# A change to a kernel

A Trainium2 kernel in raw Bass. Each change is traced through the code before it is run; then its result is given, and at the end why.

## The inputs

From the reference program:

~~~python
kernel_name = 'mk_decoder_postln_d1_seqx_r4_81aeb2'
~~~

The reference program's inputs, by name, type and shape:

~~~text
x: float32 [8, 112, 256]
ctx_1024: float32 [8, 375, 256]
mask_1x1xSxS2_ik0: int32 [1, 1, 112, 375]
L0_attn_w_qkv: float32 [256, 3072]
L0_attn_w_out: float32 [1024, 256]
L0_attn_b_out: float32 [256]
L0_xattn_Wq: float32 [256, 256]
L0_xattn_bq: float32 [256]
L0_xattn_Wk: float32 [256, 256]
L0_xattn_bk: float32 [256]
L0_xattn_Wv: float32 [256, 256]
L0_xattn_bv: float32 [256]
L0_xattn_Wo: float32 [256, 256]
L0_xattn_bo: float32 [256]
L0_ffn_up: float32 [8, 512, 256]
L0_ffn_gate: float32 [8, 512, 256]
L0_ffn_down: float32 [8, 256, 512]
L0_ffn_router: float32 [8, 256]
L0_ffn_w_up_s: float32 [512, 256]
L0_ffn_w_gate_s: float32 [512, 256]
L0_ffn_w_down_s: float32 [256, 512]
~~~

## The kernel

This version passes the check below. Parts that the changes do not touch are left out, as marked.

~~~python
from contextlib import ExitStack
import concourse.bass as bass
from concourse import mybir
dt = mybir.dt
F32, F32R, BF16, I32, U32 = dt.float32, dt.float32r, dt.bfloat16, dt.int32, dt.uint32
ALU = mybir.AluOpType
ACT = mybir.ActivationFunctionType
AX = mybir.AxisListType
B, S, C = 8, 112, 256
KC = C // 128
H = 16
D1 = 64
INNER = H * D1
G1 = 4
S2 = 375
KT = 3
SK = S2 // KT
D2 = C // H
VP = 32
E, HID = 8, 512
HT = HID // 128
T = B * S
TILE = 128
ROUTED_TILES = (T - E) // TILE + E
EPS = 1e-5
MASKED = 1e30
STRIPS = 4
GROUPS = H // STRIPS
SLOTS = B * GROUPS
RING = 2 * STRIPS
FEWEST_TILES = -(-T // TILE)
EXTRA_TILES = ROUTED_TILES - FEWEST_TILES
PAIRS = B // 2
NT = T // TILE
S_PAIR = 2 * S
WARM = 3
def build(nc, a, out):
    ctx = ExitStack()
    with ctx:
        def sb(name, shape, d=F32):
            return ctx.enter_context(nc.sbuf_tensor(name, shape, d))
        def sem(name):
            return ctx.enter_context(nc.semaphore(name))
        def sems(name, n):
            return [sem(f"{name}_{j}") for j in range(n)]
        bank = [ctx.enter_context(nc.psum_tensor(f"bank{j}", [128, 512], F32)) for j in range(8)]
        slots_x = nc.dram_tensor("slots_x", (ROUTED_TILES * TILE, C), F32, kind="Internal").ap()
        slots_s = nc.dram_tensor("slots_s", (ROUTED_TILES * TILE, C + 1), F32, kind="Internal").ap()
        ident = sb("ident", [128, 128])
        minus_half = sb("minus_half", [128, 1])
        xres = sb("xres", [128, NT, C])
        x2T = sb("x2T", [128, KC, T])
        wx = sb("wx", [128, 4, KC, C])
        cols = sb("cols", [128, 2, KC])
        rows = sb("rows", [128, 3, C])
        ybuf = sb("ybuf", [128, 2, C])
        stats = sb("stats", [128, 2, 6])
# ... lines 58 to 63 left out
        dns = sb("dns", [128, HT, C])
        blank = sb("blank", [128, C + 1])
        ids = sb("ids", [128, 2], U32)
        UG, DN = KC * 2 * HID, HT * C
        ARENA = E * (UG + DN)
        arena = sb("arena", [128, ARENA])
        top = [0]
        def carve(n):
            top[0] += n
            assert top[0] <= ARENA
            return arena[:, top[0] - n:top[0]]
# ... lines 75 to 77 left out
        v1 = [carve(INNER)[0:S] for _ in range(2)]
        qT = [carve(8 * S_PAIR).rearrange("p (k n) -> p k n", k=8) for _ in range(2)]
        kT = [carve(8 * S_PAIR).rearrange("p (k n) -> p k n", k=8) for _ in range(2)]
        oT1 = carve(8 * T).rearrange("p (k n) -> p k n", k=8)
        by_expert = arena[:, :].rearrange("p (e n) -> p e n", e=E)
        ug = by_expert[:, :, 0:UG].rearrange("p e (k n) -> p e k n", k=KC)
        dn = by_expert[:, :, UG:UG + DN].rearrange("p e (k n) -> p e k n", k=HT)
        nm1 = sb("nm1", [S, H])
        rs1 = sb("rs1", [S, H])
        rc1 = sb("rc1", [S, H])
        mid = sb("mid", [128, 1, 2 * KC * S2])
        ctxT = mid[:, 0, :].rearrange("p (b k n) -> p b k n", b=2, k=KC)
        kT2 = sb("kT2", [128, 2, KC, S2])
        qz = sb("qz", [128, 2, KC, 2, 2, S])
        v2_all = sb("v2", [128, 2 * KT * H * VP])
        v2 = v2_all[0:SK, :].rearrange("p (b k h d) -> p b k h d", b=2, k=KT, h=H)
        qscale = sb("qscale", [128, 2, S_PAIR])
        parity = sb("parity", [128, 2])
        x1T = sb("x1T", [128, KC, T])
        p2_all = sb("p2", [128, RING * S2])
        p2 = [p2_all[0:S, j * S2:(j + 1) * S2] for j in range(RING)]
        pT_all = sb("pT2", [128, RING * KT * S])
        pT2 = pT_all[:, :].rearrange("p (r t n) -> p r t n", r=RING, t=KT)
        nm2 = nm1[0:S, :]
        oT2 = sb("oT2", [128, 4, S])
        o2 = sb("o2", [S, C])
        rc2 = rc1[0:S, :]
        on2T = x1T
        mask_i = sb("mask_i", [S, S2], I32)
        mask0 = sb("mask0", [S, S2])
        allm = sb("allm", [S, 1])
        anym = sb("anym", [S, 1])
        anyw = oT2[0:S, :, :].rearrange("p k n -> p (k n)")[:, 0:128]
        bias = mask0
        p1 = [p2_all[0:S, j * G1 * S:(j + 1) * G1 * S].rearrange("p (k n) -> p k n", k=G1) for j in range(4)]
        pT1 = [pT_all[0:S, j * G1 * S:(j + 1) * G1 * S].rearrange("p (k n) -> p k n", k=G1) for j in range(4)]
        SH = 4 * TILE
# ... lines 115 to 143 left out
        hrT = spent[:, 2 * C:2 * C + HID].rearrange("p (k n) -> p k n", k=HT)
        gr = p2_all[:, 2 * C:2 * C + HID]
        zr = p2_all[:, 0:C]
        shared_r = p2_all[:, 4 * C:5 * C + 1]
        fin = [p2_all[:, j * C:(j + 1) * C] for j in (6, 7)]
        ysh = v2_all[:, 0:NT * (C + 1)].rearrange("p (b n) -> p b n", b=NT)
        mv3 = used[:, 640:642]
        st3 = used[:, 704:710]
# ... lines 152 to 159 left out
        zeroed = sem("zeroed")
        qk_pe, qk_sb, v1_pe, v1_sb = sem("qk_pe"), sem("qk_sb"), sem("v1_pe"), sem("v1_sb")
        scores1 = sems("scores1", 4)
        max1, norm1, turn1, pt1 = sem("max1"), sem("norm1"), sem("turn1"), sem("pt1")
        exp1 = sems("exp1", 4)
        rcp1 = sem("rcp1")
        pv1 = sems("pv1", 2)
        ot1 = sems("ot1", 2)
        wout1 = sem("wout1")
        xb1 = sem("xb1")
        y1, st1, ag1, ve1, rstd1, x1_done = (sem(n) for n in ("y1", "st1", "ag1", "ve1", "rstd1", "x1_done"))
        ctx_loaded = sems("ctx_loaded", 2)
        prep = sem("prep")
        q_any = sem("q_any")
        v2_ones = sem("v2_ones")
        xb2 = sem("xb2")
        x1t_pe, x1t_sb, q_pe, q_sb = (sem(n) for n in ("x1t_pe", "x1t_sb", "q_pe", "q_sb"))
        k_pe, k_sb, v_pe, v_sb = sem("k_pe"), sem("k_sb"), sem("v_pe"), sem("v_sb")
        scores2, max2, exp2, turn2 = sem("scores2"), sem("max2"), sem("exp2"), sem("turn2")
        pt2_act, pt2_dve = sem("pt2_act"), sem("pt2_dve")
        pv2 = sem("pv2")
        ot2 = sem("ot2")
        on_pe, rc_done, on_sb, ont_pe, ont_sb = (sem(n) for n in ("on_pe", "rc_done", "on_sb", "ont_pe", "ont_sb"))
        wo_pe = sem("wo_pe")
        y2, st2, ag2, ve2, rstd2, x2_done = (sem(n) for n in ("y2", "st2", "ag2", "ve2", "rstd2", "x2_done"))
        x2t_pe, x2t_sb = sem("x2t_pe"), sem("x2t_sb")
        lgt_sb = sem("lgt_sb")
        s_logit, s_route, s_incl, s_eload = sem("s_logit"), sem("s_route"), sem("s_incl"), sem("s_eload")
        sh_gu, sh_g, sh_h, sh_y, sh_ysb = (sem(n) for n in ("sh_gu", "sh_g", "sh_h", "sh_y", "sh_ysb"))
        scattered, tokens, shared_out = sem("scattered"), sem("tokens"), sem("shared_out")
        xs_loaded, shared_in = sem("xs_loaded"), sem("shared_in")
        xst_pe, xst_sb, gu_pe, g_sb, h_sb, ht_pe, ht_sb, yr_pe = (
            sem(n) for n in ("xst_pe", "xst_sb", "gu_pe", "g_sb", "h_sb", "ht_pe", "ht_sb", "yr_pe"))
        sum3, ids_sb, stats3, aggr3, ve3s, rstd3, done3, stored = (
            sem(n) for n in ("sum3", "ids_sb", "stats3", "aggr3", "ve3s", "rstd3", "done3", "stored"))
        PE_S1, PE_J1, PE_T1, PE_U1, PE_W1 = bank[0:2], bank[2:4], bank[4], bank[5:7], bank[7]
        PE_S2, PE_V2, PE_M2 = bank[0:STRIPS], bank[5], bank[6]
        PE_T2 = (bank[4], bank[7], PE_S2[0], PE_S2[1])
        PE_L2 = PE_S2[2]
        def head1(g, n):
            return 2 * G1 * (g // 2) + 2 * n + g % 2
        ROUTE_ONEHOT, ROUTE_SLOTS, ROUTE_EXPERTS = 4, 13 + NT, 19 + NT
        def routed_tiles(eng):
            eng.wait_ge(s_route, ROUTE_EXPERTS)
            return eng.value_load(extra_i[0:1, 0:1], min_val=0, max_val=EXTRA_TILES) + FEWEST_TILES
        def width(grp):
            return min(SH, T - grp * SH)
        block = ctx.enter_context(nc.Block())
        @block.sync
        def _(sp):
# ... lines 210 to 218 left out
            for j, n in enumerate(("b_out", "bv", "bo")):
                sp.dma_start(rows[:, j, :], a[n].to_broadcast([128, C])).then_inc(w_loaded["small"], 16)
            sp.dma_start(mask_i[:], a["mask"]).then_inc(w_loaded["mask"], 16)
            sp.dma_start(cols[:, 0, :], a["bq"]).then_inc(w_loaded["small"], 16)
            sp.dma_start(cols[:, 1, :], a["bk"]).then_inc(w_loaded["small"], 16)
            sp.dma_start(routerT[:], a["router"]).then_inc(w_loaded["small"], 16)
            for j, n in enumerate(("wq", "wk", "wv", "wo")):
                sp.dma_start(wx[:, j], a[n]).then_inc(w_loaded["small"], 16)
            for p in range(2):
                sp.dma_start(ctxT[:, p], a["ctxT"][p]).then_inc(ctx_loaded[p], 16)
            sp.dma_start(ugs[:], a["ug"][E]).then_inc(w_loaded["shared"], 16)
            sp.dma_start(dns[:], a["dn"][E]).then_inc(w_loaded["shared"], 16)
            sp.wait_ge(consts, 3)
            for t in range(ROUTED_TILES):
                sp.dma_start(slots_x[t * TILE:(t + 1) * TILE, :], blank[:, 0:C]).then_inc(zeroed, 16)
            for t in range(ROUTED_TILES):
                sp.dma_start(slots_s[t * TILE:(t + 1) * TILE, :], blank[:]).then_inc(zeroed, 16)
            def load_ctx(b):
                sp.wait_ge(v_pe, (b - 2) * KT + KT)
                sp.dma_start(ctxT[:, b % 2], a["ctxT"][b]).then_inc(ctx_loaded[b % 2], 16)
            load_ctx(2)
            sp.wait_ge(wout1, NT)
# ... lines 241 to 245 left out
            def load_tile(t):
                sp.dma_start(xs, slots_x[bass.ds(t * TILE, TILE), :]).then_inc(xs_loaded, 16)
            def load_shared(t):
                sp.dma_start(shared_r, slots_s[bass.ds(t * TILE, TILE), :]).then_inc(shared_in, 16)
# ... lines 250 to 267 left out
            sp.wait_ge(stored, tiles * 16)
            sp.sem_inc(pause, 1)
        @block.gpsimd
        def _(g):
            g.memset(ident[:], 0.0).then_inc(consts, 1)
            g.memset(minus_half[:], -0.5).then_inc(consts, 1)
            g.memset(blank[:, 0:C], 0.0)
            g.iota(blank[:, C:C + 1], pattern=[[0, 1]], base=1 << 20, channel_multiplier=1,
                   allow_small_or_imprecise_dtypes=True).then_inc(consts, 1)
            g.wait_ge(consts, 3)
            g.affine_select(out=ident[:], in_=ident[:], compare_op=ALU.not_equal, fill=1.0, base=0,
                            pattern=[[-1, 128]], channel_multiplier=1).then_inc(consts, 1)
            g.wait_ge(consts, 4)
            g.memset(ones[:], 1.0).then_inc(consts, 1)
            g.memset(v2_all[:], 0.0).then_inc(v2_ones, 1)
            g.wait_ge(v2_ones, 1)
            g.memset(v2[:, :, :, :, D2:D2 + 1], 1.0).then_inc(v2_ones, 1)
            g.wait_ge(consts, 5)
            g.iota(steps7[:], pattern=[[TILE, 7]], base=0, channel_multiplier=0,
                   allow_small_or_imprecise_dtypes=True).then_inc(consts, 1)
            g.iota(eidx[:], pattern=[[1, E]], base=0, channel_multiplier=0,
                   allow_small_or_imprecise_dtypes=True).then_inc(consts, 1)
            g.iota(tiles_i[:], pattern=[[1, ROUTED_TILES]], base=0, channel_multiplier=0,
                   allow_small_or_imprecise_dtypes=True).then_inc(consts, 1)
            g.wait_ge(w_loaded["x"], 16)
            g.wait_ge(w_loaded["small"], 16 * 10)
            def root(p, done):
                g.tensor_tensor(rstd[:, p:p + 1], veps[:, p:p + 1], minus_half[:], ALU.pow).then_inc(done, 1)
            for t in range(NT):
                if t >= 2:
                    g.wait_ge(y1, t - 1)
                g.tensor_tensor(xb[:, t % 2], xres[:, t], rows[:, 0], ALU.add).then_inc(xb1, 1)
                if t >= 1:
                    g.wait_ge(ve1, t)
# ... lines 302 to 304 left out
            def add_bo(t):
                g.wait_ge(x1_done, t + 1)
                if t < 2:
                    g.wait_ge(y1, NT)
                else:
                    g.wait_ge(y2, t - 1)
                g.tensor_tensor(xb[:, t % 2], xres[:, t], rows[:, 2], ALU.add).then_inc(xb2, 1)
            add_bo(0)
            add_bo(1)
# ... lines 314 to 327 left out
            g.iota(ysh[:, :, C:C + 1], pattern=[[TILE, NT]], base=0, channel_multiplier=1,
                   allow_small_or_imprecise_dtypes=True).then_inc(tokens, 1)
            g.wait_ge(tokens, 1)
            for b in range(NT):
# ... lines 332 to 335 left out
            def root3(t, p):
                g.wait_ge(ve3s, t + 1)
                g.tensor_tensor(rs3[:, p:p + 1], ve3[:, p:p + 1], minus_half[:], ALU.pow).then_inc(rstd3, 1)
            def to_out(t, p):
                g.wait_ge(done3, t + 1)
                g.sem_inc(pause, 1)
                g.indirect_dma_start(flat, bass.IndirectOffsetOnAxis(ids[:, p:p + 1], 0), fin[p], None,
                                     bounds_check=T - 1, oob_is_err=False).then_inc(stored, 16)
# ... lines 344 to 349 left out
        def _(pe):
            def project_qk(n):
                i, u = n // 8, n % 8
                if i == 0:
                    if n == 0:
                        pe.wait_ge(xT_loaded[0], 16)
                    if n > 0:
                        pe.wait_ge(w_qk[u], 16)
                elif n == 8:
                    pe.wait_ge(xT_loaded[1], 16)
                if n in (8, 9) or n >= 8 and u in (4, 5) or n >= 16 and u in (0, 1):
                    pe.wait_ge(v1_sb, 2 * (n // 4) - 2 + n % 2 + 1)
                elif n >= 2:
                    pe.wait_ge(qk_sb, n - 1)
                J = PE_J1[n % 2]
                for m in range(2):
                    if n == 0:
                        pe.wait_ge((w_first, w_qk[0])[m], 16)
                    for k in range(KC):
                        mm = pe.matmul(J[:, m * S_PAIR:(m + 1) * S_PAIR], wqk[:, 2 * u + m, k, :], xT[:, i, k, :],
                                       start=(k == 0), stop=(k == KC - 1))
                mm.then_inc(qk_pe, 1)
# ... lines 372 to 400 left out
            def turn(g, b):
                if b == 0:
                    pe.wait_ge(consts, 4)
                pe.wait_ge(norm1, b * 4 + (g + 1))
                if b * 4 + g >= 1:
                    pe.wait_ge(pt1, b * 4 + g)
                for n in range(G1):
                    mm = pe.transpose(PE_T1[0:S, n * S:(n + 1) * S], p1[g][:, n, :], ident[0:S, 0:S])
                mm.then_inc(turn1, 1)
            def value1(pair, b):
# ... lines 411 to 415 left out
                for n in range(G1):
                    for g in (2 * pair, 2 * pair + 1):
                        h = head1(g, n)
                        col = (h // 2 % 4) * S
                        mm = pe.matmul(PE_U1[pair][64 * (h % 2):64 * (h % 2) + 64, col:col + S],
                                       v1[b % 2][:, h * D1:(h + 1) * D1], pT1[g][:, n, :], start=True, stop=True)
                mm.then_inc(pv1[pair], 1)
            def out1(t):
                pe.wait_ge(ot1[1], t + 2)
                pe.wait_ge(ot1[0], t + 2)
                if t == 0:
                    pe.wait_ge(w_loaded["out"], 16)
                    pe.wait_ge(prep, 7)
                else:
                    pe.wait_ge(y1, t)
                for k in range(8):
                    mm = pe.matmul(PE_W1[:, 0:C], oT1[:, k, t * TILE:(t + 1) * TILE], wout[:, k, :], start=(k == 0), stop=(k == 7))
                mm.then_inc(wout1, 1)
            def turn_x1(t, M=PE_M2):
                pe.wait_ge(x1_done, t + 1)
                for k in range(KC):
                    mm = pe.transpose(M[:, k * TILE:(k + 1) * TILE], xres[:, t, k * 128:(k + 1) * 128], ident[:])
                mm.then_inc(x1t_pe, 1)
            def project_q(i, M=PE_M2):
                pe.wait_ge(x1t_sb, 5 if i == 1 else min(-(-(i + 1) * S_PAIR // TILE), NT))
                for m in range(KC):
                    for k in range(KC):
                        mm = pe.matmul(M[:, m * S_PAIR:(m + 1) * S_PAIR], wx[:, 0, k, m * 128:(m + 1) * 128],
                                       x1T[:, k, i * S_PAIR:(i + 1) * S_PAIR], start=(k == 0), stop=(k == KC - 1))
                mm.then_inc(q_pe, 1)
            def project_k(m, b, M=PE_M2):
                if m == 0:
                    pe.wait_ge(ctx_loaded[b % 2], (b // 2 + 1) * 16)
                for k in range(KC):
                    mm = pe.matmul(M[:, 0:S2], wx[:, 1, k, m * 128:(m + 1) * 128], ctxT[:, b % 2, k, :],
                                   start=(k == 0), stop=(k == KC - 1))
                mm.then_inc(k_pe, 1)
            def project_v(t, b, M=PE_M2):
                for k in range(KC):
                    mm = pe.matmul(M[0:SK, 0:C], ctxT[:, b % 2, k, t * SK:(t + 1) * SK], wx[:, 2, k, :],
                                   start=(k == 0), stop=(k == KC - 1))
                mm.then_inc(v_pe, 1)
            def between1(b, c):
                J = PE_J1[c % 2]
                if b < B - 1 and c < 2:
                    project_v1(b + 1, c)
                elif b < B - 2:
                    project_qk(8 + 4 * b + c - 2)
                elif b == B - 2:
                    if c == 2:
                        pe.wait_ge(w_loaded["small"], 16 * 10)
                    if c < 4:
                        pe.wait_ge(v1_sb, 2 * B - 3 + c)
                        project_k(c - 2, 0, J)
                    else:
                        pe.wait_ge(k_sb, c - 3)
                        project_v(c - 4, 0, J)
                elif c < 2:
                    pe.wait_ge(v_sb, c + 1)
                    turn_x1(c, J)
                elif c == 2:
                    pe.wait_ge(x1t_sb, 1)
                    project_v(2, 0, J)
                elif c == 3:
                    project_q(0, J)
                elif c == 4:
                    pe.wait_ge(v_sb, KT)
                    project_k(0, 1, J)
                else:
                    pe.wait_ge(q_sb, 1)
                    project_k(1, 1, J)
            pe.wait_ge(consts, 3)
            for _ in range(WARM):
                pe.matmul(PE_M2[:, 0:C], blank[:, 0:128], blank[:, 0:C], start=True, stop=True)
            for n in range(8):
                project_qk(n)
            for c in range(2):
                project_v1(0, c)
            for b in range(B):
                score1(0, b)
                if b >= 2:
                    out1(b - 2)
                between1(b, 0)
                if b < 2:
                    between1(b, 1)
                score1(1, b)
                if b >= 2:
                    between1(b, 1)
                turn(0, b)
# ... lines 505 to 513 left out
                if b == 1:
                    pe.wait_ge(prep, 5)
                    pe.matmul(PE_W1[:, 0:S], anyw, ident[0:S, 0:S], start=True, stop=True).then_inc(q_any, 1)
            def score2(n):
                b, g = n // GROUPS, n % GROUPS
# ... lines 519 to 523 left out
                else:
                    pe.wait_ge(max2, n * STRIPS)
                if g == 0:
                    pe.wait_ge(q_sb, b // 2 + 1)
                    pe.wait_ge(k_sb, (b + 1) * KC)
                m, par = g // 2, g % 2
                for r in range(STRIPS):
                    rows_r = slice(32 * r, 32 * r + 32)
                    mm = pe.matmul(PE_S2[r][0:S, 0:S2], qz[rows_r, b // 2 % 2, m, par, b % 2, :], kT2[rows_r, b % 2, m, :],
                                   start=True, stop=True)
                mm.then_inc(scores2, 1)
            def turn2_(n, r):
                pe.wait_ge(exp2, n * STRIPS + r + 1)
                if n == 0 and r == 0:
                    pe.wait_ge(pt1, 4 * B)
                elif n == 0 and r == 1:
                    pe.wait_ge(y1, NT)
                elif r == 0:
                    pe.wait_ge(pt2_act, n * 3 - 2)
                elif r == 1:
                    pe.wait_ge(pt2_act, n * 3 - 1)
                elif n + 1 < SLOTS:
                    pe.wait_ge(max2, (n + 1) * STRIPS + r - 1)
                i = n * STRIPS + r
                for t in range(KT):
                    mm = pe.transpose(PE_T2[r][0:SK, t * S:(t + 1) * S], p2[i % RING][:, t * SK:(t + 1) * SK], ident[0:S, 0:S])
                mm.then_inc(turn2, 1)
            def value2(n):
                b, g = n // GROUPS, n % GROUPS
                pe.wait_ge(pt2_act, n * 3 + 3)
                pe.wait_ge(pt2_dve, n + 1)
                if g == 0:
                    pe.wait_ge(v_sb, b * KT + KT)
                    if b == 0:
                        pe.wait_ge(ot1[0], B)
                    else:
                        pe.wait_ge(ot2, b)
                for t in range(KT):
                    for r in range(STRIPS):
                        mm = pe.matmul(PE_V2[VP * r:VP * r + VP, g * S:(g + 1) * S], v2[:, b % 2, t, g * STRIPS + r, :],
                                       pT2[0:SK, (n * STRIPS + r) % RING, t, :], start=(t == 0), stop=(t == KT - 1))
                mm.then_inc(pv2, 1)
            def turn_o(b, M=PE_M2):
                pe.wait_ge(ot2, b + 1)
                for n in range(4):
                    mm = pe.transpose(M[0:S, n * 128:(n + 1) * 128], oT2[:, n, :], ident[:])
                mm.then_inc(on_pe, 1)
            def turn_on(b, M=PE_M2):
                pe.wait_ge(on_sb, b + 1)
                for k in range(KC):
                    mm = pe.transpose(M[:, k * S:(k + 1) * S], o2[:, k * 128:(k + 1) * 128], ident[0:S, 0:S])
                mm.then_inc(ont_pe, 1)
            def out2(t):
                pe.wait_ge(ont_sb, t + 2)
                for k in range(KC):
                    mm = pe.matmul(PE_M2[:, 0:C], on2T[:, k, t * TILE:(t + 1) * TILE], wx[:, 3, k, :], start=(k == 0), stop=(k == KC - 1))
                mm.then_inc(wo_pe, 1)
            def turn_x2(t, M=PE_L2):
                pe.wait_ge(x2_done, t + 1)
                for k in range(KC):
                    mm = pe.transpose(M[:, k * TILE:(k + 1) * TILE], xres[:, t, k * 128:(k + 1) * 128], ident[:])
                mm.then_inc(x2t_pe, 1)
            def between_first(g, place):
# ... lines 587 to 604 left out
            def between(n, place):
                b, g = n // GROUPS, n % GROUPS
                if place == 1:
                    pe.wait_ge(max2, n * STRIPS + 3)
                if b == 0:
                    between_first(g, place)
# ... lines 611 to 644 left out
            def lent_banks_back(n):
                b, g = n // GROUPS, n % GROUPS
                if n >= 2:
                    pe.wait_ge(pt2_act, (n - 1) * 3)
                    pe.wait_ge(pt2_dve, n - 1)
                if g == 1 and b >= 1:
                    pe.wait_ge(v_sb, b * KT + KT)
                if g == 2 and b >= 3:
                    pe.wait_ge(x2t_sb, b - 2)
                if g == 3 and b + 1 < B:
                    pe.wait_ge(v_sb, (b + 1) * KT + 1)
                if g == 0 and b >= 1:
                    pe.wait_ge(v_sb, b * KT + 2)
            for n in range(SLOTS):
                score2(n)
# ... lines 660 to 676 left out
            def logits_first():
                pe.wait_ge(x2t_sb, NT - 1)
                for k in range(KC):
                    for j in range(STRIPS):
                        n = len(range(j, NT - 1, STRIPS))
                        tokens = x2T[:, k, :].rearrange("p (t n) -> p t n", n=TILE)[:, j:NT - 1:STRIPS, :]
                        mm = pe.matmul(bank[0][32 * j:32 * j + 32, 0:n * TILE].rearrange("p (t n) -> p t n", n=TILE), routerT[:, k, :], tokens,
                                       start=(k == 0), stop=(k == KC - 1))
                mm.then_inc(s_logit, 1)
            def logits_rest():
                pe.wait_ge(x2t_sb, NT)
                j = (NT - 1) % STRIPS
                for k in range(KC):
                    mm = pe.matmul(bank[7][32 * j:32 * j + 32, 0:TILE], routerT[:, k, :], x2T[:, k, (NT - 1) * TILE:T],
                                   start=(k == 0), stop=(k == KC - 1))
                mm.then_inc(s_logit, 1)
            def turn_logits(half):
                pe.wait_ge(lgt_sb, half + 1)
                n = 32 * min(STRIPS, NT - half * STRIPS)
                mm = pe.transpose(bank[6][:, half * 128:half * 128 + n], lgT[0:n, half * TILE:(half + 1) * TILE], ident[0:n, 0:n])
                if half:
                    mm.then_inc(s_logit, 1)
            def shared(n, part, ks=range(KC)):
                if part == 0 and n >= 2 and ks[0] == 0:
                    pe.wait_ge(sh_h, n - 1)
                grp, m = n // HT, n % HT
                for k in ks:
                    mm = pe.matmul(bank[2 + 2 * (n % 2) + part][:, 0:width(grp)], ugs[:, k, part * HID + m * 128:part * HID + (m + 1) * 128],
                                   x2T[:, k, grp * SH:grp * SH + width(grp)], start=(k == 0), stop=(k == KC - 1))
                if k == KC - 1:
                    mm.then_inc(sh_gu, 1)
            def shared_down(grp):
                pe.wait_ge(sh_h, (grp + 1) * HT)
                for n in range(width(grp) // TILE):
                    t = grp * 4 + n
                    if t >= 2:
                        pe.wait_ge(sh_ysb, t - 1)
                    for m in range(HT):
                        mm = pe.matmul(bank[6 + t % 2][:, 0:C], hTs[:, m, n * TILE:(n + 1) * TILE], dns[:, m, :],
                                       start=(m == 0), stop=(m == HT - 1))
                    mm.then_inc(sh_y, 1)
# ... lines 718 to 739 left out
            pe.matmul(bank[1][:, NT * E:2 * NT * E], ones[:], onehot.rearrange("p b e -> p (b e)"),
                      start=True, stop=True).then_inc(s_incl, 1)
            shared(2, 1, range(1, 2))
            for n in (3, 4):
# ... lines 744 to 750 left out
            XB, GB, UB, HB, YB = bank[0], bank[2], bank[4], bank[1], bank[6]
            def head_tile(t, first):
                pe.wait_ge(xs_loaded, t * 16 + 16)
                if not first:
                    pe.wait_ge(xst_sb, t)
                for k in range(KC):
                    mm = pe.transpose(XB[:, k * 128:(k + 1) * 128], xs[:, k * 128:(k + 1) * 128], ident[:])
                mm.then_inc(xst_pe, 1)
            def gate(t, e, first):
                pe.wait_ge(xst_sb, t + 1)
                if not first:
                    pe.wait_ge(g_sb, t)
                for k in range(KC):
                    mm = pe.matmul(GB[:, :], xsT[:, k, :], arena[:, bass.ds(e[k], HID)], start=(k == 0), stop=(k == KC - 1))
                mm.then_inc(gu_pe, 1)
            def up(t, e):
                for k in range(KC):
                    mm = pe.matmul(UB[:, :], xsT[:, k, :], arena[:, bass.ds(e[KC + k], HID)], start=(k == 0), stop=(k == KC - 1))
                mm.then_inc(gu_pe, 1)
            def turn_h(t, first):
                pe.wait_ge(h_sb, t + 1)
                if not first:
                    pe.wait_ge(ht_sb, t)
                for m in range(HT):
                    mm = pe.transpose(HB[:, m * 128:(m + 1) * 128], hr[:, m * 128:(m + 1) * 128], ident[:])
                mm.then_inc(ht_pe, 1)
            def down(t, e, first):
                pe.wait_ge(ht_sb, t + 1)
                if first:
                    pe.wait_ge(sh_ysb, NT)
                else:
                    pe.wait_ge(sum3, t)
                for m in range(HT):
                    mm = pe.matmul(YB[:, 0:C], hrT[:, m, :], arena[:, bass.ds(e[m], C)], start=(m == 0), stop=(m == HT - 1))
                mm.then_inc(yr_pe, 1)
            def of_expert(t, offsets):
                e = pe.value_load(expert[0:1, bass.ds(t, 1)], min_val=0, max_val=E - 1)
                return [pe.snap(e * (UG + DN) + o) for o in offsets]
            def gates_ups(t):
                return of_expert(t, [part * HID + k * 2 * HID for part in range(2) for k in range(KC)])
            def downs(t):
                return of_expert(t, [UG + m * C for m in range(HT)])
            head_tile(0, True)
            e = gates_ups(0)
            shared(7, 0)
            shared(7, 1)
            pe.wait_ge(w_experts, 32 * E)
            pe.wait_ge(sh_h, 7)
            gate(0, e, True)
            shared_down(1)
            up(0, e)
            head_tile(1, False)
            def step(t, first, last):
                e = gates_ups(t + 1)
                gate(t + 1, e, False)
                d = downs(t)
                turn_h(t, first)
                up(t + 1, e)
                if not last:
                    head_tile(t + 2, False)
                down(t, d, first)
            step(0, True, False)
            with pe.Fori(1, tiles - 2) as t:
                step(t, False, False)
            step(tiles - 2, False, True)
            d = downs(tiles - 1)
            turn_h(tiles - 1, False)
            down(tiles - 1, d, False)
        @block.scalar
        def _(act):
            def evac_v(c, b):
                act.wait_ge(v1_pe, 2 * b + c + 1)
                if b >= 2:
                    act.wait_ge(pv1[1], b - 1)
                act.activation(v1[b % 2][:, 512 * c:512 * (c + 1)], PE_J1[c][0:S, :], ACT.Copy).then_inc(v1_sb, 1)
            def exps(g, b):
                act.wait_ge(max1, b * 4 + (g + 1))
                if b >= 1:
                    act.wait_ge(turn1, b * 4 + (g - 3))
                for n in range(G1):
                    h = G1 * g + n
                    e = act.activation(p1[g][:, n, :], PE_S1[g % 2][0:S, n * S:(n + 1) * S], ACT.Exp,
                                       bias=nm1[:, h:h + 1], accum_out=rs1[:, h:h + 1])
                e.then_inc(exp1[g], 1)
            def evac_o(half, b):
                act.wait_ge(pv1[half], b + 1)
                act.activation(oT1[:, 4 * half:4 * half + 4, b * S:(b + 1) * S],
                               PE_U1[half][:, 0:4 * S].rearrange("p (k n) -> p k n", k=4), ACT.Copy).then_inc(ot1[half], 1)
            def evac_k(m, b, J=PE_M2):
                act.wait_ge(k_pe, b * KC + (m + 1))
                act.activation(kT2[:, b % 2, m, :], J[:, 0:S2], ACT.Identity, bias=cols[:, 1, m:m + 1]).then_inc(k_sb, 1)
            def evac_x1(t, M=PE_M2):
                act.wait_ge(x1t_pe, t + 1)
                act.activation(x1T[:, :, t * TILE:(t + 1) * TILE], M[:, 0:KC * TILE].rearrange("p (k n) -> p k n", k=KC),
                               ACT.Copy).then_inc(x1t_sb, 1)
            def evac_on(b):
                act.wait_ge(ont_pe, b + 1)
                act.activation(on2T[:, :, b * S:(b + 1) * S], PE_M2[:, 0:KC * S].rearrange("p (k n) -> p k n", k=KC),
                               ACT.Copy).then_inc(ont_sb, 1)
            def evac_x2(t, M=PE_L2):
                act.wait_ge(x2t_pe, t + 1)
                act.activation(x2T[:, :, t * TILE:(t + 1) * TILE], M[:, 0:KC * TILE].rearrange("p (k n) -> p k n", k=KC),
                               ACT.Copy).then_inc(x2t_sb, 1)
# ... lines 854 to 871 left out
                        evac_k(m, 0, PE_J1[m])
                evac_o(0, b)
                if b == B - 1:
                    evac_k(0, 1, PE_J1[0])
                    evac_k(1, 1, PE_J1[1])
                evac_o(1, b)
            def exps2(n, r):
                i = n * STRIPS + r
                act.wait_ge(max2, i + 1)
                act.activation(p2[i % RING], p2[i % RING], ACT.Exp, bias=nm2[:, i % H:i % H + 1], scale=-1.0).then_inc(exp2, 1)
            def evac_pt(n, r):
                i = n * STRIPS + r
                act.wait_ge(turn2, i + 1)
                if n >= 2:
                    act.wait_ge(pv2, n - 1)
                act.activation(pT2[0:SK, i % RING], PE_T2[r][0:SK, 0:KT * S].rearrange("p (k n) -> p k n", k=KT),
                               ACT.Copy).then_inc(pt2_act, 1)
            def before_exps(n):
                b, g = n // GROUPS, n % GROUPS
                if b == 0 and g >= 2:
                    evac_x1(g + 2)
                if g == 1 and 1 <= b < B - 1:
                    evac_k(0, b + 1)
            def between(n, place):
                b, g = n // GROUPS, n % GROUPS
                if (g, place) == (0, 1) and b == 0:
                    evac_x1(2)
                if (g, place) == (1, 0) and b == 0:
                    evac_x1(3)
                if (g, place) == (1, 0) and 1 <= b < B - 1:
                    evac_k(1, b + 1)
# ... lines 903 to 926 left out
            def evac_logits():
                act.wait_ge(s_logit, 1)
                act.activation(lgT[:, 0:TILE], bank[0][:, 0:TILE], ACT.Copy)
                n = 32 * ((NT - 1) % STRIPS)
                act.activation(lgT[0:n, TILE:2 * TILE], bank[0][0:n, TILE:2 * TILE], ACT.Copy).then_inc(lgt_sb, 1)
            def shared_silu(n):
                act.wait_ge(sh_gu, 2 * n + 1)
                if n >= 1:
                    act.wait_ge(sh_h, n)
                act.activation(gs[:, 0:width(n // HT)], bank[2 + 2 * (n % 2)][:, 0:width(n // HT)], ACT.Silu).then_inc(sh_g, 1)
            evac_logits()
            evac_on(B - 1)
            shared_silu(0)
            evac_x2(NT - 1, bank[1])
            for n in range(1, 2 * HT):
                shared_silu(n)
            def tile_silu(t, first):
                act.wait_ge(gu_pe, t * 2 + 1)
                if not first:
                    act.wait_ge(h_sb, t)
                act.activation(gr[:], bank[2][:], ACT.Silu).then_inc(g_sb, 1)
            def evac_h(t, first):
                act.wait_ge(ht_pe, t + 1)
                if not first:
                    act.wait_ge(yr_pe, t)
                act.activation(hrT, bank[1][:].rearrange("p (k n) -> p k n", k=HT), ACT.Copy).then_inc(ht_sb, 1)
            tiles = routed_tiles(act)
            tile_silu(0, True)
# ... lines 955 to 961 left out
        def _(v):
            def evac_qk(n):
                i, u = n // 8, n % 8
                v.wait_ge(qk_pe, n + 1)
                if i >= 2:
                    v.wait_ge(scores1[3], 2 * i - 2)
                dst = (qT if u < 4 else kT)[i % 2][:, 2 * (u % 4):2 * (u % 4) + 2, :]
                v.tensor_scalar(dst, PE_J1[n % 2][:, 0:2 * S_PAIR].rearrange("p (k n) -> p k n", k=2),
                                D1 ** -0.5 if u < 4 else 1.0, None, ALU.mult).then_inc(qk_sb, 1)
            def rowmax(g, b):
                v.wait_ge(scores1[g], b + 1)
                if b >= 1:
                    v.wait_ge(exp1[g], b)
                v.tensor_reduce(nm1[:, G1 * g:G1 * g + G1], PE_S1[g % 2][0:S, 0:G1 * S].rearrange("p (k n) -> p k n", k=G1),
                                AX.X, ALU.max, negate=True).then_inc(max1, 1)
            def normalise(g, b):
                c = slice(G1 * g, G1 * g + G1)
                v.wait_ge(exp1[g], b + 1)
                v.reciprocal(rc1[:, c], rs1[:, c]).then_inc(rcp1, 1)
                v.wait_ge(rcp1, b * 4 + (g + 1))
                v.tensor_tensor(p1[g], p1[g], rc1[:, c].unsqueeze(2).to_broadcast([S, G1, S]), ALU.mult).then_inc(norm1, 1)
            def evac_pt(g, b):
                v.wait_ge(turn1, b * 4 + (g + 1))
                if b >= 1:
                    v.wait_ge(pv1[g // 2], b)
                v.tensor_copy(pT1[g], PE_T1[0:S, 0:G1 * S].rearrange("p (k n) -> p k n", k=G1)).then_inc(pt1, 1)
            def layernorm_a(src, done, added, b, p, sy, ss, sa, sv):
                v.wait_ge(done, b + 1)
                v.wait_ge(added, b + 1)
                v.tensor_tensor(ybuf[:, p], src, xb[:, p], ALU.add).then_inc(sy, 1)
                v.wait_ge(sy, b + 1)
                v.bn_stats(stats[:, p], ybuf[:, p]).then_inc(ss, 1)
                v.wait_ge(ss, b + 1)
                v.sem_inc(pause, 1)
                v.bn_aggr(mv[:, p], stats[:, p]).then_inc(sa, 1)
                v.wait_ge(sa, b + 1)
                v.tensor_scalar(veps[:, p:p + 1], mv[:, p, 1:2], EPS, None, ALU.add).then_inc(sv, 1)
            def ln1_a(t):
                layernorm_a(PE_W1[:, 0:C], wout1, xb1, t, t % 2, y1, st1, ag1, ve1)
            def ln1_b(t):
                p = t % 2
                v.wait_ge(rstd1, t + 1)
                v.tensor_scalar(xres[:, t], ybuf[:, p], mv[:, p, 0:1], rstd[:, p:p + 1], ALU.subtract, ALU.mult).then_inc(x1_done, 1)
            def mask_bias():
                v.wait_ge(w_loaded["mask"], 16)
                v.tensor_scalar(mask0[:], mask_i[:], 0.0, None, ALU.is_equal).then_inc(prep, 1)
                v.wait_ge(prep, 1)
                v.tensor_reduce(allm[:], mask0[:], AX.X, ALU.min).then_inc(prep, 1)
                v.wait_ge(prep, 2)
                v.tensor_scalar(anym[:], allm[:], -1.0, 1.0, ALU.mult, ALU.add).then_inc(prep, 1)
                v.wait_ge(prep, 3)
                v.wait_ge(consts, 5)
                v.tensor_scalar(anyw, ones[0:S, :], anym[:], None, ALU.mult).then_inc(prep, 1)
                v.tensor_scalar(bias[:], mask0[:], anym[:], MASKED, ALU.mult, ALU.mult).then_inc(prep, 1)
            def query_scale():
                v.wait_ge(q_any, 1)
                v.wait_ge(consts, 4)
                v.tensor_reduce(parity[:], ident[:].rearrange("p (a two d) -> p two a d", two=2, d=D2), AX.XY, ALU.add).then_inc(prep, 1)
                v.wait_ge(prep, 6)
                for par in range(2):
                    last = v.tensor_scalar(qscale[:, par].rearrange("p (j n) -> p j n", j=2),
                                           PE_W1[:, 0:S].unsqueeze(1).to_broadcast([128, 2, S]),
                                           parity[:, par:par + 1], -D2 ** -0.5, ALU.mult, ALU.mult)
                last.then_inc(prep, 1)
            def evac_q(i, M=PE_M2):
                v.wait_ge(q_pe, i + 1)
                if i == 0:
                    v.wait_ge(prep, 7)
                if i >= 2:
                    v.wait_ge(scores2, (2 * i - 2) * GROUPS)
                for m in range(KC):
                    last = v.scalar_tensor_tensor(out=qz[:, i % 2, m].rearrange("p a j n -> p a (j n)"),
                                                  in0=M[:, m * S_PAIR:(m + 1) * S_PAIR].unsqueeze(1).to_broadcast([128, 2, S_PAIR]),
                                                  scalar=cols[:, 0, m:m + 1], in1=qscale[:], op0=ALU.add, op1=ALU.mult)
                last.then_inc(q_sb, 1)
            def evac_v(t, b, M=PE_M2):
                v.wait_ge(v_pe, b * KT + (t + 1))
                v.tensor_tensor(v2[:, b % 2, t, :, 0:D2], M[0:SK, 0:C].rearrange("p (h d) -> p h d", h=H),
                                rows[0:SK, 1, :].rearrange("p (h d) -> p h d", h=H), ALU.add).then_inc(v_sb, 1)
            for n in range(8):
                evac_qk(n)
            for b in range(B):
                rowmax(0, b)
                rowmax(1, b)
                normalise(0, b)
                if b >= 2:
                    ln1_a(b - 2)
                rowmax(2, b)
                normalise(1, b)
                if b == B - 1:
                    evac_pt(0, b)
                rowmax(3, b)
                if b < B - 1:
                    evac_pt(0, b)
# ... lines 1056 to 1081 left out
                if b == 1:
                    query_scale()
            def mask_and_max(n, r):
                i = n * STRIPS + r
                v.wait_ge(scores2, n + 1)
                if i >= RING:
                    v.wait_ge(turn2, i - RING + 1)
                v.sem_inc(pause, 1)
                v.tensor_tensor_reduce(p2[i % RING], PE_S2[r][0:S, 0:S2], bias[:], 1.0, 3e38, ALU.add, ALU.min,
                                       accum_out=nm2[:, i % H:i % H + 1]).then_inc(max2, 1)
            def evac_pt2(n):
                i = n * STRIPS + STRIPS - 1
                v.wait_ge(turn2, i + 1)
                if n >= 2:
                    v.wait_ge(pv2, n - 1)
                v.tensor_copy(pT2[0:SK, i % RING], PE_T2[STRIPS - 1][0:SK, 0:KT * S].rearrange("p (k n) -> p k n", k=KT)).then_inc(pt2_dve, 1)
            def evac_ot(b):
                v.wait_ge(pv2, GROUPS * (b + 1))
                if b >= 1:
                    v.wait_ge(on_pe, b)
                v.tensor_copy(oT2[:], PE_V2[:, 0:4 * S].rearrange("p (k n) -> p k n", k=4)).then_inc(ot2, 1)
            def normalise2(b, M=PE_M2):
                o = M[0:S, :].rearrange("p (h d) -> p h d", h=H)
                v.wait_ge(on_pe, b + 1)
                v.reciprocal(rc2[:].unsqueeze(2), o[:, :, D2:D2 + 1]).then_inc(rc_done, 1)
                v.wait_ge(rc_done, b + 1)
                v.tensor_tensor(o2[:].rearrange("p (h d) -> p h d", h=H), o[:, :, 0:D2],
                                rc2[:].unsqueeze(2).to_broadcast([S, H, D2]), ALU.mult).then_inc(on_sb, 1)
            def ln2_a(t):
                layernorm_a(PE_M2[:, 0:C], wo_pe, xb2, t, t % 2, y2, st2, ag2, ve2)
            def ln2_b(t):
                p = t % 2
                v.wait_ge(rstd2, t + 1)
                v.tensor_scalar(xres[:, t], ybuf[:, p], mv[:, p, 0:1], rstd[:, p:p + 1], ALU.subtract, ALU.mult).then_inc(x2_done, 1)
# ... lines 1116 to 1158 left out
            def shared_product(k):
                v.wait_ge(sh_g, k + 1)
                v.wait_ge(sh_gu, 2 * k + 2)
                v.tensor_tensor(hTs[:, k % HT, 0:width(k // HT)], gs[:, 0:width(k // HT)], bank[3 + 2 * (k % 2)][:, 0:width(k // HT)], ALU.mult).then_inc(sh_h, 1)
            n = [0]
            def chain(ins):
                n[0] += 1
                ins.then_inc(s_route, 1)
                v.wait_ge(s_route, n[0])
            shared_product(0)
            v.wait_ge(s_logit, 2)
            rest = slice(32 * ((NT - 1) % STRIPS), 32 * ((NT - 1) % STRIPS) + 32)
            v.tensor_copy(lgT[rest, TILE:2 * TILE], bank[7][rest, 0:TILE]).then_inc(lgt_sb, 1)
            v.wait_ge(s_logit, 3)
            chain(v.tensor_copy(logit, bank[6][:, 0:NT * 32].rearrange("p (b e) -> p b e", b=NT)[:, :, 0:E]))
# ... lines 1174 to 1194 left out
            for e in range(E):
                if e == 0:
                    v.tensor_copy(ends[:, 1:2], ntile[:, 0:1]).then_inc(s_eload, 1)
                else:
                    v.wait_ge(s_eload, e)
                    v.tensor_tensor(ends[:, e + 1:e + 2], ends[:, e:e + 1], ntile[:, e:e + 1], ALU.add).then_inc(s_eload, 1)
            v.wait_ge(s_eload, E)
            shared_product(3)
# ... lines 1203 to 1217 left out
            def shared_sum(b):
                v.wait_ge(sh_y, b + 1)
                v.tensor_tensor(ysh[:, b, 0:C], bank[6 + b % 2][:, 0:C], xres[:, b], ALU.add).then_inc(sh_ysb, 1)
            v.wait_ge(x2_done, NT)
            for b in range(4):
                shared_sum(b)
            for k in range(4, 7):
                if k == 4:
                    v.wait_ge(sh_y, 4)
                shared_product(k)
            def evac_x(t, first):
                v.wait_ge(xst_pe, t + 1)
                if not first:
                    v.wait_ge(gu_pe, t * 2)
                v.tensor_copy(xsT, bank[0][:, 0:KC * 128].rearrange("p (k n) -> p k n", k=KC)).then_inc(xst_sb, 1)
            def product(t, first):
                v.wait_ge(g_sb, t + 1)
                v.wait_ge(gu_pe, t * 2 + 2)
                if not first:
                    v.wait_ge(ht_pe, t)
                v.tensor_tensor(hr[:], gr[:], bank[4][:], ALU.mult).then_inc(h_sb, 1)
            def finish(t, first, p=0):
                v.wait_ge(yr_pe, t + 1)
                v.wait_ge(shared_in, t * 16 + 16)
                if not first:
                    v.wait_ge(done3, t)
                v.tensor_tensor(zr, bank[6][:, 0:C], shared_r[:, 0:C], ALU.add).then_inc(sum3, 1)
                if not first and p == 0:
                    v.wait_ge(stored, t * 16)
# ... lines 1247 to 1252 left out
                v.wait_ge(aggr3, t + 1)
                v.tensor_scalar(ve3[:, p:p + 1], mv3[:, 1:2], EPS, None, ALU.add).then_inc(ve3s, 1)
                v.wait_ge(rstd3, t + 1)
                v.tensor_scalar(fin[p], zr, mv3[:, 0:1], rs3[:, p:p + 1], ALU.subtract, ALU.mult).then_inc(done3, 1)
# ... lines 1257 to 1273 left out
def kernel(**inputs):
# ... lines 1275 to 1278 left out
    def tiles(w):
        return np.ascontiguousarray(w.reshape(-1, 128, w.shape[1]).transpose(1, 0, 2))
    def split(w, n):
        return np.ascontiguousarray(w.reshape(KC, 128, n, -1).transpose(1, 2, 0, 3))
    def per_batch(x):
        return np.ascontiguousarray(x.transpose(0, 2, 1).reshape(B, KC, 128, -1).transpose(0, 2, 1, 3))
    def by_group(w, axis):
        split = w.shape[:axis] + (2, STRIPS, 2, D2) + w.shape[axis + 1:]
        return np.ascontiguousarray(np.swapaxes(w.reshape(split), axis + 1, axis + 2).reshape(w.shape))
# ... lines 1288 to 1312 left out
    aps = {n: nc.dram_tensor("in_" + n, v.shape, dt.from_np(v.dtype), kind="ExternalInput").ap() for n, v in arrays.items()}
    out = nc.dram_tensor("out_x", (B, S, C), F32, kind="ExternalOutput").ap()
# ... lines 1315 to 1318 left out
~~~

## The check

Each version is built for the chip and then run in the instruction-level simulator with its race detector on. The run must end, and the outputs must be finite and agree with the reference within bounds. A version can fail by a data race, a semaphore race, a deadlock, NaN or inf, wrong values, a read of memory that it has not written, or a refusal by the build. The simulator fills memory that was never written with NaN and refuses most reads of bytes that still belong to an earlier tile.

## Change 1, to the kernel above

~~~diff
--- before.py
+++ after.py
@@ -14,7 +14,8 @@
 G1 = 4
 S2 = 375
 KT = 3
-SK = S2 // KT
+SP = S2 + S2 % 2
+KEYS = [(128 * t, min(128 * t + 128, S2)) for t in range(KT)]
 D2 = C // H
 VP = 32
 E, HID = 8, 512
@@ -90,12 +91,13 @@
         kT2 = sb("kT2", [128, 2, KC, S2])
         qz = sb("qz", [128, 2, KC, 2, 2, S])
         v2_all = sb("v2", [128, 2 * KT * H * VP])
-        v2 = v2_all[0:SK, :].rearrange("p (b k h d) -> p b k h d", b=2, k=KT, h=H)
+        v2 = v2_all[:, :].rearrange("p (b k h d) -> p b k h d", b=2, k=KT, h=H)
         qscale = sb("qscale", [128, 2, S_PAIR])
         parity = sb("parity", [128, 2])
         x1T = sb("x1T", [128, KC, T])
-        p2_all = sb("p2", [128, RING * S2])
-        p2 = [p2_all[0:S, j * S2:(j + 1) * S2] for j in range(RING)]
+        p2_all = sb("p2", [128, RING * SP])
+        p2_rows = p2_all[0:S, :].rearrange("p (r n) -> p r n", r=RING)
+        p2 = [p2_rows[:, j, 0:S2] for j in range(RING)]
         pT_all = sb("pT2", [128, RING * KT * S])
         pT2 = pT_all[:, :].rearrange("p (r t n) -> p r t n", r=RING, t=KT)
         nm2 = nm1[0:S, :]
@@ -451,8 +453,9 @@
                                    start=(k == 0), stop=(k == KC - 1))
                 mm.then_inc(k_pe, 1)
             def project_v(t, b, M=PE_M2):
+                k0, k1 = KEYS[t]
                 for k in range(KC):
-                    mm = pe.matmul(M[0:SK, 0:C], ctxT[:, b % 2, k, t * SK:(t + 1) * SK], wx[:, 2, k, :],
+                    mm = pe.matmul(M[0:k1 - k0, 0:C], ctxT[:, b % 2, k, k0:k1], wx[:, 2, k, :],
                                    start=(k == 0), stop=(k == KC - 1))
                 mm.then_inc(v_pe, 1)
             def between1(b, c):
@@ -546,7 +549,8 @@
                     pe.wait_ge(max2, (n + 1) * STRIPS + r - 1)
                 i = n * STRIPS + r
                 for t in range(KT):
-                    mm = pe.transpose(PE_T2[r][0:SK, t * S:(t + 1) * S], p2[i % RING][:, t * SK:(t + 1) * SK], ident[0:S, 0:S])
+                    k0, k1 = KEYS[t][0], min(KEYS[t][0] + 128, SP)
+                    mm = pe.transpose(PE_T2[r][0:k1 - k0, t * S:(t + 1) * S], p2_rows[:, i % RING, k0:k1], ident[0:S, 0:S])
                 mm.then_inc(turn2, 1)
             def value2(n):
                 b, g = n // GROUPS, n % GROUPS
@@ -559,9 +563,10 @@
                     else:
                         pe.wait_ge(ot2, b)
                 for t in range(KT):
+                    n_keys = KEYS[t][1] - KEYS[t][0]
                     for r in range(STRIPS):
-                        mm = pe.matmul(PE_V2[VP * r:VP * r + VP, g * S:(g + 1) * S], v2[:, b % 2, t, g * STRIPS + r, :],
-                                       pT2[0:SK, (n * STRIPS + r) % RING, t, :], start=(t == 0), stop=(t == KT - 1))
+                        mm = pe.matmul(PE_V2[VP * r:VP * r + VP, g * S:(g + 1) * S], v2[0:n_keys, b % 2, t, g * STRIPS + r, :],
+                                       pT2[0:n_keys, (n * STRIPS + r) % RING, t, :], start=(t == 0), stop=(t == KT - 1))
                 mm.then_inc(pv2, 1)
             def turn_o(b, M=PE_M2):
                 pe.wait_ge(ot2, b + 1)
@@ -884,7 +889,7 @@
                 act.wait_ge(turn2, i + 1)
                 if n >= 2:
                     act.wait_ge(pv2, n - 1)
-                act.activation(pT2[0:SK, i % RING], PE_T2[r][0:SK, 0:KT * S].rearrange("p (k n) -> p k n", k=KT),
+                act.activation(pT2[:, i % RING], PE_T2[r][:, 0:KT * S].rearrange("p (k n) -> p k n", k=KT),
                                ACT.Copy).then_inc(pt2_act, 1)
             def before_exps(n):
                 b, g = n // GROUPS, n % GROUPS
@@ -1035,9 +1040,10 @@
                                                   scalar=cols[:, 0, m:m + 1], in1=qscale[:], op0=ALU.add, op1=ALU.mult)
                 last.then_inc(q_sb, 1)
             def evac_v(t, b, M=PE_M2):
+                n_keys = KEYS[t][1] - KEYS[t][0]
                 v.wait_ge(v_pe, b * KT + (t + 1))
-                v.tensor_tensor(v2[:, b % 2, t, :, 0:D2], M[0:SK, 0:C].rearrange("p (h d) -> p h d", h=H),
-                                rows[0:SK, 1, :].rearrange("p (h d) -> p h d", h=H), ALU.add).then_inc(v_sb, 1)
+                v.tensor_tensor(v2[0:n_keys, b % 2, t, :, 0:D2], M[0:n_keys, 0:C].rearrange("p (h d) -> p h d", h=H),
+                                rows[0:n_keys, 1, :].rearrange("p (h d) -> p h d", h=H), ALU.add).then_inc(v_sb, 1)
             for n in range(8):
                 evac_qk(n)
             for b in range(B):
@@ -1094,7 +1100,7 @@
                 v.wait_ge(turn2, i + 1)
                 if n >= 2:
                     v.wait_ge(pv2, n - 1)
-                v.tensor_copy(pT2[0:SK, i % RING], PE_T2[STRIPS - 1][0:SK, 0:KT * S].rearrange("p (k n) -> p k n", k=KT)).then_inc(pt2_dve, 1)
+                v.tensor_copy(pT2[:, i % RING], PE_T2[STRIPS - 1][:, 0:KT * S].rearrange("p (k n) -> p k n", k=KT)).then_inc(pt2_dve, 1)
             def evac_ot(b):
                 v.wait_ge(pv2, GROUPS * (b + 1))
                 if b >= 1:
~~~

### Trace

1. The diff, hunk by hunk.
   - Constants: `SK` = 125 goes; `SP` = 375 + 1 = 376; `KEYS` = (0,128), (128,256), (256,375).
   - `v2` takes all 128 partitions of `v2_all`. `p2_all` grows from 8·375 = 3000 to 8·376 = 3008 columns. `p2_rows` is the whole 376-column slot, and `p2[j]` its first 375 columns.
   - `project_v`: output rows and ctxT columns follow `KEYS` (128, 128, 119).
   - `turn2_`: transposes `p2_rows[:, i % RING, k0:k1]` with `k1` capped at `SP`, into `PE_T2[r][0:k1 - k0, ...]`.
   - `value2`: contraction over `n_keys` partitions of `v2` and `pT2`.
   - ACT `evac_pt` and DVE `evac_pt2`: copy all 128 partitions instead of 125.
   - DVE `evac_v`: `n_keys` partitions of `v2`, M and `rows`.
   - No semaphore, wait or increment changes.

2. Constants and space. The `p2_all` growth is 8 columns of 4 bytes, 32 bytes per partition. `SP` differs from the Python argument `sp`. Every printed use of `SK` is replaced; the lines left out cannot be checked for it.

3. `project_v` and `evac_v`. For t=0 the matmul is ctxT columns 0:128 into M[0:128, 0:256]; for t=1 columns 128:256; for t=2 columns 256:375 into M[0:119]. `evac_v` reads exactly 128, 128 and 119 rows of M. `rows` is `[128, 3, C]`, loaded by `a[n].to_broadcast([128, C])`, so rows 125 to 127 hold the bias. Each output is 256 fp32 columns, half a bank. The keys 0..374 are covered once. Closed.

4. `v2` ones. `g.memset(v2_all[:], 0.0)` covers 128 partitions, then `g.memset(v2[:, :, :, :, D2:D2 + 1], 1.0)` now also covers 128, after `g.wait_ge(v2_ones, 1)`. For t=2 partitions 119..127 keep a one in column 16 and zero elsewhere, but `value2` reads `v2[0:n_keys]`, with `n_keys` = 119. The denominator therefore counts 375 keys. Closed.

5. Writers of `p2_rows`. `mask_and_max` writes `p2[i % RING]`, 375 columns; `exps2` reads and writes the same 375. Column 375 of a slot is written by neither. `turn2_` for t=2 has k0 = 256 and k1 = min(384, 376) = 376, so it reads 120 columns, 375 among them. Who writes that column earlier? `p1` aliases `p2_all` columns 0 to 4·448 − 1 = 1791 on partitions 0:112. The pad columns are at 376r + 375: 375, 751, 1127, 1503, 1879, 2255, 2631, 3007. Slots 0..3 hold old `p1` values, finite, written by ACT and then normalised by DVE before `turn1`. The PE waited on `norm1` for those, so that read is ordered.

6. Slots 4..7: 1879 and above lie beyond 1791. The later aliases of `p2_all` (`gr`, `zr`, `shared_r`, `fin`) reach at most 8·256 = 2048 and belong to the routed phase, after the attention. The printed code has no memset of `p2_all`. At n=1, i = 4..7, the transpose thus reads a column without a printed writer. This is a read of unwritten SBUF on all 112 partitions, in the second slot group.

7. Does that value spread? The Trainium skill gives a PE transpose as `out = in.T @ identity`, so column 375 lands in PSUM partition 119 only. `value2` for t=2 reads `pT2[0:119]`, which excludes row 119. The final numbers are not affected by it, but the read itself still happens.

8. The PSUM side, n=0, r=0. `PE_T2[0]` is bank[4]. The three transposes write [0:128, 0:112], [0:128, 112:224] and [0:120, 224:336]. ACT then runs `act.activation(pT2[:, i % RING], PE_T2[r][:, 0:KT * S]...` over partitions 0..127 and columns 0..335. Has anything written partitions 120..127, columns 224..335? Bank 4 is also `PE_T1`, whose printed writer is `pe.transpose(PE_T1[0:S, n * S:(n + 1) * S], ...)`, partitions 0..111 only. `wait_ge(turn2, i + 1)` orders the read after the transposes, but those do not write the rows. So 8 partitions by 112 columns are read without a writer.

9. Could zeroing come with a first matmul? The skill's account of PSUM says that `first_mm` clears written bits over the bank and quadrants, not data, and that bytes not written keep their old data. In the quadrant 96..127 partitions 120..127 therefore stay as they were. GpSimd memsets cannot reach PSUM either. Nothing printed fills them.

10. The other three banks. Bank 7 (`PE_W1`) was written on 128 partitions in columns 0:256 by `out1`, so columns 256..335 of partitions 120..127 have no printed writer. Banks 0 and 1: `PE_S2[r][0:S, 0:S2]` writes 112 partitions and the printed reads of `PE_S1` also use 0:S; `score1` is partly left out. Strip 3 goes through `evac_pt2`, with the same full-partition read. Before the change both copies read [0:125], and all three transposes wrote 125 rows, so every byte read had a writer.

11. Downstream of step 8: unwritten rows go into `pT2[120:128, slot, 2, :]`, and `value2` reads rows 0..118 for t=2. If such a read were let through, attention would be right. The check, however, lists a read of unwritten memory as a failure of its own.

12. Order and races. `evac_pt` waits on `pv2` before overwriting a slot from two groups back; the added rows fall under the same waits. `p2` slot reuse waits on `turn2`, which covers the wider transposes. `PE_V2` outputs stay at 32-partition strips. Operands start at partition 0 and stay within 128, and each PSUM output stays within its bank. No race or deadlock appears.

13. Weighing. First met is step 8: on the first trip of the cross attention, ACT copies bank 4 partitions 120..127 of the third key block, which no printed instruction writes; this holds on every schedule. Step 6 follows at n=1. The nature of step 8 is a read of never-written memory. The forecast is a failure by that read; a pass would need the simulator to ignore bytes that no result uses.

Verdict before the run: it reads memory that it has not written, or goes out of bounds (chance of passing: 10 in 100).

### Result

The version read memory that it had not written, or went out of bounds.

~~~text
RuntimeError: Attempt to read data for psum tensor bank4 (id: 5) accessed memory that's partially uninitialized
~~~

## Trying a fix

Step 8 holds: `bank4` is `PE_T2[0]`, and the `[:, 0:KT * S]` read by `evac_pt` takes unwritten partitions 120..127 of block 2; `evac_pt2` matches. Step 6 adds column 375. The repair holds copies and transposes to `KEYS`; `value2` uses nothing more.

~~~diff
--- before.py
+++ after.py
@@ -550,5 +550,5 @@
                 i = n * STRIPS + r
                 for t in range(KT):
-                    k0, k1 = KEYS[t][0], min(KEYS[t][0] + 128, SP)
+                    k0, k1 = KEYS[t]
                     mm = pe.transpose(PE_T2[r][0:k1 - k0, t * S:(t + 1) * S], p2_rows[:, i % RING, k0:k1], ident[0:S, 0:S])
                 mm.then_inc(turn2, 1)
@@ -890,6 +890,7 @@
                 if n >= 2:
                     act.wait_ge(pv2, n - 1)
-                act.activation(pT2[:, i % RING], PE_T2[r][:, 0:KT * S].rearrange("p (k n) -> p k n", k=KT),
-                               ACT.Copy).then_inc(pt2_act, 1)
+                t, n_keys = KT - 1, S2 - KEYS[-1][0]
+                act.activation(pT2[:, i % RING, 0:t], PE_T2[r][:, 0:t * S].rearrange("p (k n) -> p k n", k=t), ACT.Copy)
+                act.activation(pT2[0:n_keys, i % RING, t, :], PE_T2[r][0:n_keys, t * S:KT * S], ACT.Copy).then_inc(pt2_act, 1)
             def before_exps(n):
                 b, g = n // GROUPS, n % GROUPS
@@ -1101,5 +1102,7 @@
                 if n >= 2:
                     v.wait_ge(pv2, n - 1)
-                v.tensor_copy(pT2[:, i % RING], PE_T2[STRIPS - 1][:, 0:KT * S].rearrange("p (k n) -> p k n", k=KT)).then_inc(pt2_dve, 1)
+                t, n_keys = KT - 1, S2 - KEYS[-1][0]
+                v.tensor_copy(pT2[:, i % RING, 0:t], PE_T2[STRIPS - 1][:, 0:t * S].rearrange("p (k n) -> p k n", k=t))
+                v.tensor_copy(pT2[0:n_keys, i % RING, t, :], PE_T2[STRIPS - 1][0:n_keys, t * S:KT * S]).then_inc(pt2_dve, 1)
             def evac_ot(b):
                 v.wait_ge(pv2, GROUPS * (b + 1))
~~~

Blocks 0 and 1 are written and copied on 128 partitions, block 2 on 119, and column 375 is no longer read. The new risk is the first copy of each pair, which carries no increment. The last copy on the same engine signals, as in `exps` and `evac_q`, so the counts stay. Left-out uses of the changed layouts remain a small risk. A pass is likely. Chance of passing: 90 in 100.

The patched version passed the check.

The run confirms that the patched version passes the check; it was not run on a chip. The patch cures the fault: each copy takes only rows its transposes wrote. It gives up the 376-wide transpose and the single evacuation, now two instructions, while `SP` still spaces the slots with a pad column that no printed read through `p2` or `p2_rows` takes. The transpose hunk was not tested alone, so column 375 as a second fault is not proven.

## Why change 1 failed

The deciding rule is the check's own: every byte that a copy out of PSUM reads must have been written, and a wait on `turn2` orders a read but writes nothing. Before the change one constant, `SK`, set the height of the transposes and of both copies, so the two could not drift apart.

On a chip the stale rows would only reach `pT2[120:128]`, while `value2` reads `pT2[0:119]` for that block, so by the code only the checker objects (not run).

The trace in hindsight. The forecast was right, and step 8 decided it. The result settles the doubt whether bytes that no result uses are tolerated in the copy out of `bank4`: they are not. Step 10 rested partly on left-out lines, such as those of `score1`. Step 6 named a second possible fault, column 375 of ring slots 4..7; no run reached it, so it is not shown by a run. The patched version no longer reads that column, and its shorter copies also cover the banks of step 10.

To carry over. When uneven blocks replace equal ones and a single evacuation copies them all at full height, compare the rows that the shortest block writes with the rows read, and find a writer for every padding column that is read.
